# A change to a kernel

A Trainium2 kernel in raw Bass. Each change is traced through the code before it is run; then its result is given, and at the end why.

## The inputs

From the reference program:

~~~python
kernel_name = 'mk_prb_d1_jaxref_r8_92d24f'
~~~

The reference program's inputs, by name, type and shape:

~~~text
L0_attn_x: float32 [2, 1024, 128]
L0_attn_in_proj_w: float32 [4, 384, 128]
L0_attn_in_proj_b: float32 [4, 384]
L0_attn_out_proj_w: float32 [4, 128, 128]
L0_attn_out_proj_b: float32 [4, 128]
L0_attn_ffn1_w: float32 [4, 512, 128]
L0_attn_ffn1_b: float32 [4, 512]
L0_attn_ffn2_w: float32 [4, 128, 512]
L0_attn_ffn2_b: float32 [4, 128]
L0_attn_ln1_w: float32 [4, 128]
L0_attn_ln1_b: float32 [4, 128]
L0_attn_ln2_w: float32 [4, 128]
L0_attn_ln2_b: float32 [4, 128]
L0_attn_final_w: float32 [128]
L0_attn_final_b: float32 [128]
L0_ffn_router_w: float32 [128, 8]
L0_ffn_router_b: float32 [8]
L0_ffn_w1: float32 [8, 128, 512]
L0_ffn_b1: float32 [8, 512]
L0_ffn_w2: float32 [8, 512, 128]
L0_ffn_b2: float32 [8, 128]
~~~

## The kernel

This version passes the check below. Parts that the changes do not touch are left out, as marked.

~~~python
from contextlib import ExitStack
import concourse.bass as bass
from concourse import mybir
F32 = mybir.dt.float32
BF16 = mybir.dt.bfloat16
U32 = mybir.dt.uint32
ALU = mybir.AluOpType
ACT = mybir.ActivationFunctionType
AXX = mybir.AxisListType.X
ds = bass.ds
B, T, D, L, H, F, E = 2, 1024, 128, 4, 16, 512, 8
P = 128
HD = D // H
NT = B * T // P
TB = T // P
G = 4
UN = B * H // G
FT = F // P
ROWS = 64
# ... lines 20 to 23 left out
K_PARTS = (0, 1, 0, 2, 0, 1)
P1_GROUPS = []
for _i in range(TB):
# ... lines 27 to 50 stand in the diff
        def sem(name):
            return ctx.enter_context(nc.semaphore(name))
        def dram(name, shape, dt=F32):
            return nc.dram_tensor(name, shape, dt, kind="Internal").ap()
        PS = ctx.enter_context(nc.psum_tensor("PS", [P, 8, 512], F32))
        kst = dram("kst", [B, H, ROWS, T], BF16)
        qst = dram("qst", [B, H, ROWS, T], BF16)
        onum = dram("onum", [UN, G * HD, T])
        oden = dram("oden", [UN * G, T])
        orec = dram("orec", [UN * G, T])
# ... lines 61 to 68 stand in the diff
        b2e = sb("b2e", [E, D])
        finw = sb("finw", [P, 2, D])
        wA = sb("wA", [P, 3 * D + 4])
        wV = sb("wV", [P, D])
        wR = sb("wR", [P, 2, D])
        wB = sb("wB", [P, D + 2])
        NW = 2 * F + FT
        wE = [sb(f"wE{i}", [P, NW]) for i in range(3)]
        xin = sb("xin", [P, NT, D])
        xr = sb("xr", [P, NT, D])
        acc = sb("acc", [P, NT, D])
        xc = sb("xc", [P, NT, D])
        xn0T = sb("xn0T", [P, B, T])
        xnT = sb("xnT", [P, B, T])
# ... lines 83 to 98 left out
        OT = x32[:, :, 0, :]
        rT = x32[:, :, 1, :]
# ... lines 101 to 103 left out
        Kop = sb("Kop", [P, 2, 2, T], BF16)
        Qop = sb("Qop", [P, 2, 2, T], BF16)
        mx = sb("mx", [P, 2, TB, G, 2])
# ... lines 107 to 109 left out
        mrow = sb("mrow", [G * 3, 2, T], BF16)
        PR = sb("PR", [P, 4, 2, 512])
        osb = sb("osb", [P, 2, 512])
# ... lines 113 to 125 stand in the diff
        c_m = [sem(f"c_m{i}") for i in range(2)]
# ... lines 127 to 135 stand in the diff
        xv = x.rearrange("b (t p) d -> p (b t) d", p=P)
# ... lines 137 to 145 stand in the diff
        @block.sync
# ... lines 147 to 154 stand in the diff
                sp.dma_start(dst, src).then_inc(S["c_const"], 16)
            for b in range(B):
                for dst, src in ((kst, kcov), (qst, qcov)):
                    sp.dma_start(dst[b, :, 6 * HD:ROWS, :].rearrange("h r t -> h (r t)"), src)\
                        .then_inc(S["c_con"], 16)
            sp.wait_ge(S["c_con"], 64)
# ... lines 161 to 167 left out
            def minus_max(U, par):
                sp.wait_ge(S["s_mrow"], U + 1 + CR_M)
                for h in range(G):
                    sp.dma_start(Qop[64 * (h % 2) + MROW:64 * (h % 2) + MROW + 3, par, h // 2, :],
                                 mrow[3 * h:3 * h + 3, par, :]).then_inc(c_m[par], 16)
            def outputs(u, U, qh):
                sp.wait_ge(S["s_oev"], 2 * U + qh + 1 + CR_OEV)
                cols = slice(512 * qh, 512 * qh + 512)
                for h in range(G):
                    sp.dma_start(onum[ds(u, 1), HD * h:HD * h + HD, cols].rearrange("u r t -> (u r) t"),
                                 osb[32 * h:32 * h + HD, qh, :]).then_inc(c_o[qh], 16)
                sp.dma_start(oden[ds(G * u, G), cols], osb[HD:P:32, qh, :]).then_inc(c_o[qh], 16)
            def stage(l, u, par, more):
                U = 8 * l + u
                minus_max(U, par)
                outputs(u, U, 0)
                if more:
                    sp.wait_ge(S["s_s2"], 24 * U + 16)
                    load(u + 2, U, par, 0)
# ... lines 187 to 192 stand in the diff
                for e in range(2):
                    sp.dma_start(wE[e][:, :], moe[ds(2 * l + e, 1), :, :].rearrange("l p n -> (l p) n"))\
                        .then_inc(S["c_wA"], 16)
                for b in range(B):
                    for s, stg, which in ((0, qst, Q_PARTS), (1, kst, K_PARTS)):
                        for part, done in ((0, "s_hi"), (1, "s_mid"), (2, "s_lo")):
                            sp.wait_ge(S[done], 4 * l + 2 * b + s + 1)
# ... lines 200 to 203 left out
                    wait_apart(sp, c_stg[b], 192 * (l + 1))
                    if b == 0:
# ... lines 206 to 208 left out
                        sp.dma_start(wB[:, :], cB[ds(l, 1), :, NW:]
                                     .rearrange("l p n -> (l p) n")).then_inc(S["c_wB"], 16)
                        sp.dma_start(wE[2][:, :], cB[ds(l, 1), :, 0:NW]
                                     .rearrange("l p n -> (l p) n")).then_inc(S["c_wB"], 16)
                        sp.dma_start(wR[:, :, :], rA[ds(l, 1), 1:3, :].to_broadcast([P, 2, D]))\
                            .then_inc(S["c_wB"], 16)
# ... lines 215 to 240 stand in the diff
            sp.wait_ge(S["c_out"], 32)
        @block.gpsimd
        def _(pool):
            pool.memset(mhalf[:, :], -0.5).then_inc(S["s_ms"], 1)
            pool.memset(vbuf[:, :, :, :, :], 1.0).then_inc(S["s_ms"], 1)
            pool.memset(mx[:, :, :, :, :], -3.0e38).then_inc(S["s_ms"], 1)
            pool.wait_ge(S["s_ms"], 3)
            def rstd_of(idx, h):
                pool.wait_ge(S["s_lnve"], idx + 1)
                pool.tensor_tensor(rstd[:, h, :], ve[:, h, :], mhalf[:, :], ALU.pow).then_inc(S["s_lnrs"], 1)
            def split(l, b, s):
                n = 4 * l + 2 * b + s
                pool.wait_ge(S["s_hi"], n + 1)
                pool.tensor_tensor(x32[:, b, s, :], x32[:, b, s, :], parts[:, 0, b, s, :], ALU.subtract)\
                    .then_inc(S["s_r"], 1)
# ... lines 256 to 263 stand in the diff
                                 vsb[:, ds(u, 1), :, :].rearrange("p u k (g e) -> p (u k) g e", g=G))\
                    .then_inc(S["s_vb"], 1)
            def max_parts(U, par):
                wait_apart(pool, S["s_negm"], U + 1)
# ... lines 268 to 276 left out
            def stage(l, u, par):
                U = 8 * l + u
                wait_apart(pool, S["s_pv"], 12 * U + CR_PV)
                values(u + 1, 1 - par)
                max_parts(U + 1, 1 - par)
            for h in range(2):
                rstd_of(h, h)
            with pool.Fori(0, L, 1) as l:
                for h in range(2):
                    rstd_of(4 * l + 2 + h, h)
                for b in range(B):
                    for s in range(2):
                        split(l, b, s)
                wait_apart(pool, S["s_vev"], 2 * l + 2)
                values(0, 0)
# ... lines 292 to 306 stand in the diff
        def _(act):
            act.sem_inc(S["s_exp"], CR_EXP)
# ... lines 309 to 317 stand in the diff
                    act.activation(dst[:, h, :], src, ACT.Identity, scale=w[0], bias=w[1]).then_inc(S["s_lnev"], 1)
            def gelu(l, c):
                m = CH * l + c
                for f in range(FT):
                    act.wait_ge(S["s_h"], 4 * m + f + 1)
# ... lines 323 to 329 stand in the diff
            def exps(U, t):
                n = P2_JOBS[t][3]
                for a in range(2):
                    c = 2 * t + a
                    act.wait_ge(S["s_s2"], 24 * U + c + 1)
                    if a == 0:
                        act.wait_ge(S["s_pv"], 12 * U + t - 1 + CR_PV)
                    act.activation(PR[:, 2 * (t % 2) + a, :, 0:n], PS[:, 2 * (c % 2):2 * (c % 2) + 2, 0:n], ACT.Exp)\
                        .then_inc(S["s_exp"], 1)
            def sums_out(U, qh):
# ... lines 340 to 355 stand in the diff
            act.activation(gT[:, :], PS[0:E, 4:8, :], ACT.Copy).then_inc(S["s_gT"], 1)
# ... lines 357 to 363 stand in the diff
                        act.wait_ge(S["s_q32"], n + 1)
# ... lines 365 to 402 stand in the diff
                    for f in range(FT):
# ... lines 404 to 457 stand in the diff
                                last = pe.matmul(PS[:, 2 * (c % 2) + j, 64 * cc:64 * cc + 64], mk2[rr, cc, :],
                                                 idb[rr, rr], start=False, stop=(cc == 1))
                    last.then_inc(S["s_s2"], 1)
            def p2_values(U, par, t):
                qh, kt, q0, n = P2_JOBS[t]
                if t == 0:
                    pe.wait_ge(S["s_vb"], U + 1)
                if kt == 0:
                    pe.wait_ge(S["s_oev"], 2 * U + qh + CR_OEV)
                pe.wait_ge(S["s_exp"], 24 * U + 2 * t + 2 + CR_EXP)
                for h in range(G):
                    last = pe.matmul(PS[32 * h:32 * h + 32, 4, q0 - 512 * qh:512], vbuf[:, par, kt, h, :],
# ... lines 470 to 479 stand in the diff
                                pe.wait_ge(c_m[par], 64 * (nth + 1))
# ... lines 481 to 500 stand in the diff
                                 start=True, stop=True)
            last.then_inc(S["s_lgp"], 1)
# ... lines 503 to 509 left out
                                 start=True, stop=True)
            last.then_inc(S["s_a0p"], 1)
# ... lines 512 to 518 stand in the diff
                    for s in range(2):
                        if b == 1:
# ... lines 521 to 525 left out
                    for t in range(TB):
                        last = pe.matmul(PS[:, 4 + 2 * b + t // 4, P * (t % 4):P * (t % 4) + P],
                                         xnT[:, b, P * t:P * t + P], wA[:, 2 * D:3 * D], start=True, stop=True)
                    last.then_inc(S["s_v"], 1)
# ... lines 530 to 574 stand in the diff
                for t in range(TB):
                    last = dve.bn_stats(st[:, h, t, :], src[:, TB * h + t, :])
                last.then_inc(S["s_lnst"], 1)
                wait_apart(dve, S["s_lnst"], idx + 1)
                for t in range(TB):
                    last = dve.bn_aggr(mv[:, h, t, :], st[:, h, t, :])
                last.then_inc(S["s_lnag"], 1)
                dve.wait_ge(S["s_lnag"], idx + 1)
                dve.tensor_scalar(ve[:, h, :], mv[:, h, :, 1], EPS, None, ALU.add).then_inc(S["s_lnve"], 1)
            def ln_apply(idx, h, src, dst):
                dve.wait_ge(S["s_lnrs"], idx + 1)
                for t in range(TB):
                    last = dve.tensor_scalar(dst[:, TB * h + t, :], src[:, TB * h + t, :], mv[:, h, t, 0:1],
                                             rstd[:, h, t:t + 1], ALU.subtract, ALU.mult)
                last.then_inc(S["s_lnxc"], 1)
# ... lines 590 to 615 stand in the diff
                    .then_inc(S["s_negm"], 1)
            for h in range(2):
                dve.wait_ge(S["c_x"], 16 * 2)
                ln_stats(h, h, xin, xr)
                ln_apply(h, h, xin, xr)
            dve.wait_ge(S["c_const"], 16 * 9)
            dve.wait_ge(S["s_lgp"], 1)
            dve.tensor_tensor(lg[:, :, :], PS[:, 4, 0:NT * E].rearrange("p (t e) -> p t e", e=E),
                              rb[:, :].unsqueeze(1).to_broadcast([P, NT, E]), ALU.add).then_inc(S["s_lg"], 1)
# ... lines 625 to 639 left out
            for k in range(2):
                dve.tensor_tensor(eq[:, k, :, :], io8[:, :].unsqueeze(1).to_broadcast([P, NT, E]),
                                  i8f[:, :, k:k + 1].to_broadcast([P, NT, E]), ALU.is_equal).then_inc(S["s_g"], 1)
            dve.wait_ge(S["s_g"], 5)
            dve.tensor_tensor(g2[:, :], ge[:, :], g1[:, :], ALU.mult).then_inc(S["s_g"], 1)
# ... lines 645 to 650 left out
            dve.tensor_tensor(gate[:, :, :], eq[:, 0, :, :], eq[:, 1, :, :], ALU.add).then_inc(S["s_gate"], 1)
# ... lines 652 to 655 left out
            dve.wait_ge(S["s_gate"], 1)
            dve.wait_ge(S["s_ms"], 3)
# ... lines 658 to 664 stand in the diff
                for b in range(B):
                    for s in range(2):
                        n = 4 * l + 2 * b + s
                        dve.wait_ge(S["s_qk"], n + 1)
                        dve.tensor_scalar(x32[:, b, s, :], PS[:, 2 * s:2 + 2 * s, :].rearrange("p a n -> p (a n)"),
                                          wA[:, 3 * D + 2 + s:3 * D + 3 + s], QSCALE if s == 0 else 1.0,
                                          ALU.add, ALU.mult).then_inc(S["s_q32"], 1)
                    dve.wait_ge(S["s_v"], 2 * l + b + 1)
                    for a in range(2):
                        last = dve.tensor_tensor(
                            vsb[:, 4 * b:4 * b + 4, 4 * a:4 * a + 4, :].rearrange("p g k e -> p k g e"),
                            PS[:, 4 + 2 * b + a, :].rearrange("p (k g e) -> p k g e", k=4, g=4),
                            wV[:, :].rearrange("p (o g e) -> p o g e", o=1, g=4).to_broadcast([P, 4, 4, G * HD]),
                            ALU.add)
# ... lines 679 to 722 stand in the diff
                dve.wait_ge(S["s_lnxc"], 4 * L + 3 + h)
                o = xc[:, TB * h:TB * h + TB, :]
                for k, (other, op) in enumerate(((finw[:, 0:1, :].to_broadcast([P, TB, D]), ALU.mult),
# ... lines 726 to 728 left out
                    dve.tensor_tensor(o, o, other, op).then_inc(S["s_fin"], 1)
                    dve.wait_ge(S["s_fin"], 4 * h + k + 1)
def bf16_bits(a):
    import numpy as np
    w = np.ascontiguousarray(a, np.float32).view(np.uint32).astype(np.uint64)
    return ((w + 0x7FFF + ((w >> 16) & 1)) >> 16).astype(np.uint16)
def bf16_parts(a, n=3):
# ... lines 736 to 738 left out
    for _ in range(n):
        bits = bf16_bits(r)
        out.append(bits)
        r = r - (bits.astype(np.uint32) << 16).view(np.float32).astype(np.float64)
    return out
# ... lines 744 to 757 stand in the diff
    for h in range(H):
        pos = slopes[h].astype(np.float64) * np.arange(T)
# ... lines 760 to 763 left out
        qcon[h, 0:3] = one
        kcon[h, 3:6] = one
# ... lines 766 to 772 stand in the diff
    import concourse.bacc as _bacc
    from concourse import mybir as _mybir
# ... lines 775 to 783 left out
    layout = dict(
        x=a["a_x"],
        cA=cat([a["a_in_proj_w"].transpose(0, 2, 1), col(a["a_ln1_w"]), col(a["a_ln1_b"]),
                col(bi[:, 0:D]), col(bi[:, D:2 * D])], axis=2),
        rA=_np.stack([bi[:, 2 * D:], a["a_out_proj_b"], a["a_ffn2_b"]], axis=1),
        cB=cat([a["a_ffn1_w"].transpose(0, 2, 1), tiles(a["a_ffn2_w"].transpose(0, 2, 1)),
                a["a_ffn1_b"].reshape(L, FT, P).transpose(0, 2, 1),
                a["a_out_proj_w"].transpose(0, 2, 1), col(a["a_ln2_w"]), col(a["a_ln2_b"])], axis=2),
        moe=cat([a["m_w1"], tiles(a["m_w2"]), a["m_b1"].reshape(E, FT, P).transpose(0, 2, 1)], axis=2),
        router_w=a["m_router_w"],
        rb_b2=cat([_np.pad(a["m_router_b"], (0, D - E))[None], a["m_b2"]], axis=0),
        fin=_np.stack([a["a_final_w"], a["a_final_b"]]),
# ... lines 796 to 807 left out
~~~

## The check

Each version is built for the chip and then run in the instruction-level simulator with its race detector on. The run must end, and the outputs must be finite and agree with the reference within bounds. A version can fail by a data race, a semaphore race, a deadlock, NaN or inf, wrong values, a read of memory that it has not written, or a refusal by the build. The simulator fills memory that was never written with NaN and refuses most reads of bytes that still belong to an earlier tile. The race detector takes semaphore waits and drains, with what follows from them, as order. Queue order serves between TensorE's matmuls and transposes, except in the row-tile case below; on another engine it does not order a compute instruction's write after an earlier compute instruction's read, whatever the distance. It also counts as data races, when nothing orders them, two engines on one PSUM bank and 32-partition quadrant, reads included; two matmuls from different row tiles of one tiling mode into one bank and quadrant; and two Pool instructions in which different Q7 cores both read or both write the same 16 partitions, the cores being counted from each operand's start partition. A wait on an engine's compute instruction covers its earlier compute instructions. Most reads of SBUF or PSUM bytes last written under another tensor's name are refused, padding included.

## Change 1, to the kernel above

~~~diff
--- before.py
+++ after.py
@@ -27,24 +27,17 @@
     for _c in range(1 if _i < 4 else 2):
         P1_GROUPS.append((_i, _c, 512 * _c, min(512, P * (_i + 1) - 512 * _c)))
 P1N = G * len(P1_GROUPS)
-T_AFTER = 3
 P2_JOBS = [(qh, kt, max(512 * qh, P * kt), 512 * (qh + 1) - max(512 * qh, P * kt))
            for qh in range(2) for kt in range(4 * (qh + 1))]
 JOBN = len(P2_JOBS)
 JOB_AFTER = (3, 4, 4, 5, 6, 6, 7, 8, 8, 9, 10, 11)
-CH = 12
-def p1_places(with_turn):
-    places = {}
-    pos = 0
-    for g in range(len(P1_GROUPS)):
-        if with_turn and g == T_AFTER:
-            places["turn"] = pos
-            pos += 1
-        for h in range(G):
-            places[G * g + h] = pos
-            pos += 1
-    return places
-def build(nc, x, cA, rA, cB, moe, router_w, rb_b2, fin, ident, identb, iota, m1, m2, kcon, qcon, out):
+CH = 6
+SCH = 6
+TURN_AFTER = 1
+H_AFTER = (2, 4, 6, 8)
+GELU_AFTER = 9
+DIAG = [kt >= 4 * qh for qh, kt, _, _ in P2_JOBS]
+def build(nc, x, cA, rA, cB, moe, router_w, rb_b2, fin, ident, identb, iota, mask, m2, kcon, qcon, out):
     with ExitStack() as ctx:
         def sb(name, shape, dt=F32):
             return ctx.enter_context(nc.sbuf_tensor(name, shape, dt))
@@ -61,8 +54,8 @@
         idf = sb("idf", [P, P])
         idb = sb("idb", [P, P], BF16)
         io8 = sb("io8", [P, E])
-        mk1 = sb("mk1", [P, 2, P], BF16)
         mk2 = sb("mk2", [P, 2, P], BF16)
+        mkw = sb("mkw", [P, 512])
         mhalf = sb("mhalf", [P, TB])
         rw = sb("rw", [P, E])
         rb = sb("rb", [P, E])
@@ -113,13 +106,13 @@
         den = sb("den", [P, 2, P])
         hb = sb("hb", [P, 2, FT, 512])
         gcur = sb("gcur", [P, 2, NT])
-        names = """c_const c_x c_wA c_wB c_stg0 c_stg1 c_con c_den c_rec c_OT c_out
+        names = """c_const c_x c_wA c_wB c_stg0 c_stg1 c_con c_out
             s_lnst s_lnag s_lnve s_lnrs s_lnxc s_lnT s_lnev
             s_ms s_lgp s_lg s_v8 s_i8 s_gd s_ge s_g s_gate s_gTp s_gT s_a0p s_a0
             s_qk s_q32 s_v s_vev s_hi s_r s_mid s_lo s_bias
             s_p1 s_p1m s_negm s_mpool s_turn s_mrow s_vb
             s_s2 s_exp s_pv s_oev s_rc s_onT s_wo s_woev
-            s_h s_gelu s_y s_yev s_fin""".split()
+            s_h s_gelu s_y s_yev s_sh s_shev s_sg s_sy s_syev s_fin""".split()
         S = {n: sem(n) for n in names}
         c_ldl = [sem(f"c_ldl{i}") for i in range(2)]
         c_ldr = [sem(f"c_ldr{i}") for i in range(2)]
@@ -127,9 +120,12 @@
         c_o = [sem(f"c_o{i}") for i in range(2)]
         s_gc = sem("s_gc")
         passed = sem("passed")
+        c_den = [sem(f"c_den{b}") for b in range(B)]
+        c_rec = [sem(f"c_rec{b}") for b in range(B)]
+        c_OT = [sem(f"c_OT{b}") for b in range(B)]
         c_stg = [S["c_stg0"], S["c_stg1"]]
         ODMA = 16 * 5
-        CR_EXP, CR_PV, CR_OEV, CR_GELU, CR_Y, CR_YEV, CR_M = 2, 2, 1, 4, 2, 4, 1
+        CR_EXP, CR_PV, CR_OEV, CR_GELU, CR_Y, CR_YEV, CR_M, CR_SG, CR_SY = 2, 2, 1, 4, 2, 4, 1, 1, 1
         block = ctx.enter_context(nc.Block())
         kcov = kcon.bitcast(BF16).rearrange("h r t -> h (r t)")
         qcov = qcon.bitcast(BF16).rearrange("h r t -> h (r t)")
@@ -137,9 +133,8 @@
         ov = out.rearrange("b (t p) d -> p (b t) d", p=P)
         kun = kst.rearrange("b (g a j) r t -> (b g) (j r) a t", a=2, j=2)
         qun = qst.rearrange("b (g a j) r t -> (b g) (j r) a t", a=2, j=2)
-        stage_places, first_places = p1_places(True), p1_places(False)
-        turn_bank = 5 + stage_places["turn"] % 3
-        TURN = PS[:, turn_bank, :].bitcast(BF16)[0:3 * G, :]
+        TURN = PS[:, 7, :].bitcast(BF16)[0:3 * G, :]
+        x0 = xn0T[:, :, :].rearrange("p b t -> p (b t)")
         def wait_apart(eng, semaphore, value):
             eng.wait_ge(semaphore, value)
             eng.sem_inc(passed, 1)
@@ -147,8 +142,9 @@
         def _(sp):
             for h in range(2):
                 sp.dma_start(xin[:, TB * h:TB * h + TB, :], xv[:, TB * h:TB * h + TB, :]).then_inc(S["c_x"], 16)
-            for dst, src in ((idf[:, :], ident), (idb[:, :], identb.bitcast(BF16)), (io8[:, :], iota), (mk1[:, :, :], m1.bitcast(BF16)),
-                             (mk2[:, :, :], m2.bitcast(BF16)), (rw[:, :], router_w),
+            for dst, src in ((idf[:, :], ident), (idb[:, :], identb.bitcast(BF16)), (io8[:, :], iota), (mkw[:, :], mask),
+                             (mk2[:, :, :], m2.bitcast(BF16)),
+                             (rw[:, :], router_w),
                              (rb[:, :], rb_b2[0:1, 0:E].to_broadcast([P, E])),
                              (b2e[:, :], rb_b2[1:1 + E, :]),
                              (finw[:, :, :], fin.unsqueeze(0).to_broadcast([P, 2, D]))):
@@ -187,6 +183,18 @@
                     sp.wait_ge(S["s_s2"], 24 * U + 24)
                     load(u + 2, U, par, 1)
                 outputs(u, U, 1)
+            def normaliser(l, b):
+                rows = slice(UN * G // 2 * b, UN * G // 2 * (b + 1))
+                for qh in range(2):
+                    sp.wait_ge(c_o[qh], ODMA * (8 * l + 4 * b + 4) + ODMA)
+                sp.dma_start(den[:, b, :], oden[rows, :].rearrange("h (c n) -> (h c) n", n=P)).then_inc(c_den[b], 16)
+                sp.dma_start(OT[:, b, :], onum[4 * b:4 * b + 4, :, :].rearrange("u r t -> (u r) t"))\
+                    .then_inc(c_OT[b], 16)
+                sp.wait_ge(S["s_rc"], 2 * l + b + 1)
+                sp.dma_start(orec[rows, :].rearrange("h (c n) -> (h c) n", n=P), den[:, b, :])\
+                    .then_inc(c_rec[b], 16)
+                sp.wait_ge(c_rec[b], 16 * l + 16)
+                sp.dma_start(rT[:, b, :], orec[rows, :].unsqueeze(1).to_broadcast([H, HD, T])).then_inc(c_OT[b], 16)
             with sp.Fori(0, L, 1) as l:
                 sp.dma_start(wA[:, :], cA[ds(l, 1), :, :].rearrange("l p n -> (l p) n")).then_inc(S["c_wA"], 16)
                 sp.dma_start(wV[:, :], rA[ds(l, 1), 0, :].to_broadcast([P, D])).then_inc(S["c_wA"], 16)
@@ -215,26 +223,12 @@
                 with sp.Fori(0, UN // 2 - 1, 1) as i:
                     stage(l, 2 * i, 0, True)
                     stage(l, 2 * i + 1, 1, True)
-                stage(l, UN - 2, 0, False)
+                minus_max(8 * l + UN - 2, 0)
+                normaliser(l, 0)
+                outputs(UN - 2, 8 * l + UN - 2, 0)
+                outputs(UN - 2, 8 * l + UN - 2, 1)
                 stage(l, UN - 1, 1, False)
-                for qh in range(2):
-                    sp.wait_ge(c_o[qh], ODMA * (8 * l + 8) + ODMA)
-                for b in range(B):
-                    rows = slice(UN * G // 2 * b, UN * G // 2 * (b + 1))
-                    sp.dma_start(den[:, b, :], oden[rows, :].rearrange("h (c n) -> (h c) n", n=P))\
-                        .then_inc(S["c_den"], 16)
-                    sp.dma_start(OT[:, b, :], onum[4 * b:4 * b + 4, :, :].rearrange("u r t -> (u r) t"))\
-                        .then_inc(S["c_OT"], 16)
-                for b in range(B):
-                    rows = slice(UN * G // 2 * b, UN * G // 2 * (b + 1))
-                    sp.wait_ge(S["s_rc"], 2 * l + b + 1)
-                    sp.dma_start(orec[rows, :].rearrange("h (c n) -> (h c) n", n=P), den[:, b, :])\
-                        .then_inc(S["c_rec"], 16)
-                sp.wait_ge(S["c_rec"], 32 * l + 32)
-                for b in range(B):
-                    rows = slice(UN * G // 2 * b, UN * G // 2 * (b + 1))
-                    sp.dma_start(rT[:, b, :], orec[rows, :].unsqueeze(1).to_broadcast([H, HD, T]))\
-                        .then_inc(S["c_OT"], 16)
+                normaliser(l, 1)
             for h in range(2):
                 sp.wait_ge(S["s_fin"], 4 * h + 4)
                 sp.dma_start(ov[:, TB * h:TB * h + TB, :], xc[:, TB * h:TB * h + TB, :]).then_inc(S["c_out"], 16)
@@ -256,8 +250,9 @@
                 pool.wait_ge(S["s_mid"], n + 1)
                 pool.tensor_tensor(parts[:, 2, b, s, :], x32[:, b, s, :], parts[:, 1, b, s, :], ALU.subtract)\
                     .then_inc(S["s_lo"], 1)
-            def add_bias(row):
-                pool.tensor_tensor(xr[:, :, :], xr[:, :, :], wR[:, row:row + 1, :].to_broadcast([P, NT, D]), ALU.add)\
+            def add_bias(row, h):
+                half = xr[:, TB * h:TB * h + TB, :]
+                pool.tensor_tensor(half, half, wR[:, row:row + 1, :].to_broadcast([P, TB, D]), ALU.add)\
                     .then_inc(S["s_bias"], 1)
             def values(u, par):
                 pool.tensor_copy(vbuf[:, par, :, :, 0:HD],
@@ -292,15 +287,16 @@
                 max_parts(8 * l, 0)
                 pool.wait_ge(S["c_wB"], 48 * (l + 1))
                 pool.wait_ge(S["s_lnxc"], 4 * l + 4)
-                add_bias(0)
+                for h in range(2):
+                    add_bias(0, h)
                 with pool.Fori(0, UN // 2 - 1, 1) as i:
                     stage(l, 2 * i, 0)
                     stage(l, 2 * i + 1, 1)
                 stage(l, UN - 2, 0)
                 for h in range(2):
                     rstd_of(4 * l + 4 + h, h)
-                pool.wait_ge(S["s_lnxc"], 4 * l + 6)
-                add_bias(1)
+                    pool.wait_ge(S["s_lnxc"], 4 * l + 5 + h)
+                    add_bias(1, h)
             for h in range(2):
                 rstd_of(4 * L + 2 + h, h)
         @block.scalar
@@ -309,9 +305,10 @@
             act.sem_inc(S["s_oev"], CR_OEV)
             act.sem_inc(S["s_gelu"], CR_GELU)
             act.sem_inc(S["s_mrow"], CR_M)
-            def ln_out(idx, h, dst, w):
+            act.sem_inc(S["s_sg"], CR_SG)
+            def ln_out(idx, h, bank, dst, w):
                 act.wait_ge(S["s_lnT"], idx + 1)
-                src = PS[:, 4 + 2 * h:6 + 2 * h, :]
+                src = PS[:, bank:bank + 2, :]
                 if w is None:
                     act.activation(dst[:, h, :], src, ACT.Copy).then_inc(S["s_lnev"], 1)
                 else:
@@ -323,7 +320,7 @@
                     if f == 0:
                         act.wait_ge(S["s_y"], m - 1 + CR_Y)
                     act.activation(hb[:, c % 2, f, :], PS[:, f, :], ACT.Gelu,
-                                   bias=wE[c // 4][:, 2 * F + f:2 * F + f + 1]).then_inc(S["s_gelu"], 1)
+                                   bias=wE[min(c, 2)][:, 2 * F + f:2 * F + f + 1]).then_inc(S["s_gelu"], 1)
             def turn_out(U, par):
                 act.wait_ge(S["s_turn"], U + 1)
                 act.activation(mrow[:, par, :], TURN, ACT.Copy).then_inc(S["s_mrow"], 1)
@@ -340,16 +337,21 @@
                 act.wait_ge(S["s_pv"], 12 * U + (4, 12)[qh] + CR_PV)
                 act.wait_ge(c_o[qh], ODMA * U + ODMA)
                 act.activation(osb[:, qh, :], PS[:, 4, :], ACT.Copy).then_inc(S["s_oev"], 1)
-            def stage(l, u, par):
+            def stage(l, u, par, i=None):
                 U = 8 * l + u
                 turn_out(U, par)
                 for t in range(JOBN):
                     exps(U, t)
                     if t == 5:
                         sums_out(U, 0)
+                    if t == GELU_AFTER and i is not None:
+                        m = SCH * l + u
+                        act.wait_ge(S["s_shev"], 4 * m + 4)
+                        act.wait_ge(S["s_sy"], m + CR_SY)
+                        act.activation(hb[:, 1, :, :], hb[:, 0, :, :], ACT.Gelu).then_inc(S["s_sg"], 1)
                 sums_out(U, 1)
             for h in range(2):
-                ln_out(h, h, xn0T, None)
+                ln_out(h, h, 4 + 2 * h, xn0T, None)
             act.wait_ge(S["s_gd"], 1)
             act.activation(ge[:, :], gd[:, :], ACT.Exp).then_inc(S["s_ge"], 1)
             act.wait_ge(S["s_gTp"], 1)
@@ -357,7 +359,7 @@
             with act.Fori(0, L, 1) as l:
                 act.wait_ge(S["c_wA"], 64 * (l + 1))
                 for h in range(2):
-                    ln_out(4 * l + 2 + h, h, xnT, (wA[:, 3 * D:3 * D + 1], wA[:, 3 * D + 1:3 * D + 2]))
+                    ln_out(4 * l + 2 + h, h, 4 + 2 * h, xnT, (wA[:, 3 * D:3 * D + 1], wA[:, 3 * D + 1:3 * D + 2]))
                 for b in range(B):
                     for s in range(2):
                         n = 4 * l + 2 * b + s
@@ -365,38 +367,40 @@
                         act.activation(parts[:, 0, b, s, :], x32[:, b, s, :], ACT.Copy).then_inc(S["s_hi"], 1)
                         act.wait_ge(S["s_r"], n + 1)
                         act.activation(parts[:, 1, b, s, :], x32[:, b, s, :], ACT.Copy).then_inc(S["s_mid"], 1)
-                for c in range(8):
+                for c in range(2):
                     gelu(l, c)
                 with act.Fori(0, UN // 2 - 1, 1) as i:
-                    stage(l, 2 * i, 0)
-                    stage(l, 2 * i + 1, 1)
+                    stage(l, 2 * i, 0, i)
+                    stage(l, 2 * i + 1, 1, i)
                 stage(l, UN - 2, 0)
                 stage(l, UN - 1, 1)
                 act.wait_ge(S["c_wB"], 48 * (l + 1))
                 for h in range(2):
-                    ln_out(4 * l + 4 + h, h, xnT, (wB[:, D:D + 1], wB[:, D + 1:D + 2]))
-                for c in range(8, 12):
-                    gelu(l, c)
+                    ln_out(4 * l + 4 + h, h, 5, xnT, (wB[:, D:D + 1], wB[:, D + 1:D + 2]))
+                    for c in range(2 + 2 * h, 4 + 2 * h):
+                        gelu(l, c)
         @block.tensor
         def _(pe):
             pe.sem_inc(S["s_pv"], CR_PV)
             pe.sem_inc(S["s_y"], CR_Y)
-            def ln_turn(idx, h, src):
+            pe.sem_inc(S["s_sy"], CR_SY)
+            def ln_turn(idx, h, bank, src):
                 pe.wait_ge(S["s_lnxc"], idx + 1)
                 for t in range(TB):
-                    last = pe.transpose(PS[:, 4 + 2 * h + t // 4, P * (t % 4):P * (t % 4) + P], src[:, TB * h + t, :],
+                    last = pe.transpose(PS[:, bank + t // 4, P * (t % 4):P * (t % 4) + P], src[:, TB * h + t, :],
                                         idf[:, :])
                 last.then_inc(S["s_lnT"], 1)
             def expert_h(l, c, src):
                 m = CH * l + c
-                w = wE[c // 4]
-                tok = src[:, (c % 4) // 2, 512 * (c % 2):512 * (c % 2) + 512]
+                w = wE[min(c, 2)]
+                n = 3 if c < 2 else c - 2
+                tok = src[:, n // 2, 512 * (n % 2):512 * (n % 2) + 512]
                 for f in range(FT):
                     pe.wait_ge(S["s_gelu"], 4 * m - 4 + f + 1 + CR_GELU)
                     pe.matmul(PS[:, f, :], w[:, P * f:P * f + P], tok, start=True, stop=True).then_inc(S["s_h"], 1)
             def expert_y(l, c):
                 m = CH * l + c
-                w = wE[c // 4]
+                w = wE[min(c, 2)]
                 pe.wait_ge(S["s_gelu"], 4 * m + 4 + CR_GELU)
                 pe.wait_ge(S["s_yev"], m + CR_YEV)
                 for j in range(4):
@@ -404,54 +408,50 @@
                         last = pe.matmul(PS[:, 4, P * j:P * j + P], hb[:, c % 2, f, P * j:P * j + P],
                                          w[:, F + P * f:F + P * f + P], start=(f == 0), stop=(f == FT - 1))
                 last.then_inc(S["s_y"], 1)
-            def p1_group(U, par, g, places):
+            def p1_group(U, par, g, first=False):
                 i, c, k0, n = P1_GROUPS[g]
-                diag = P * i >= k0 and P * i < k0 + n
                 for h in range(G):
                     k = G * g + h
-                    pos = places[k]
-                    if pos >= 3:
-                        before = next(q for q, p in places.items() if p == pos - 3)
-                        if before == "turn":
-                            pe.wait_ge(S["s_mrow"], U - 1 + 1 + CR_M)
-                        else:
-                            pe.wait_ge(S["s_p1m"], P1N * U + before + 1)
-                    elif "turn" in places:
-                        pe.wait_ge(S["s_negm"], U)
+                    if k >= 2 or not first:
+                        pe.wait_ge(S["s_p1m"], P1N * U + k - 1)
                     a, j = h // 2, h % 2
-                    bank = 5 + pos % 3
                     r = slice(ROWS * j, ROWS * j + MROW)
-                    rr = slice(ROWS * j, ROWS * j + ROWS)
-                    last = pe.matmul(PS[:, bank, 0:n], Qop[r, par, a, P * i:P * i + P], Kop[r, par, a, k0:k0 + n],
-                                     start=True, stop=not diag)
-                    if diag:
-                        for cc in range(2):
-                            o = n - P + 64 * cc
-                            last = pe.matmul(PS[:, bank, o:o + 64], mk1[rr, cc, :], idb[rr, rr],
-                                             start=False, stop=(cc == 1))
-                    last.then_inc(S["s_p1"], 1)
+                    pe.matmul(PS[:, 5 + k % 2, 0:n], Qop[r, par, a, P * i:P * i + P], Kop[r, par, a, k0:k0 + n],
+                              start=True, stop=True).then_inc(S["s_p1"], 1)
             def operands(n, par, half):
                 pe.wait_ge((c_ldl, c_ldr)[half][par], 32 * (n + 1))
-            def turn(U, par, more):
+            def turn(U, par, m):
                 pe.wait_ge(S["s_mpool"], 4 * U + 4)
-                if more:
-                    pe.wait_ge(S["s_p1m"], P1N * U + P1N + 1 +
-                               next(k for k, p in stage_places.items() if p == stage_places["turn"] - 3))
+                if m is not None:
+                    pe.wait_ge(S["s_syev"], m + CR_SY)
                 for i in range(TB):
                     last = pe.transpose(TURN[:, P * i:P * i + P],
                                         mp[:, par, i, :, :].rearrange("p g c -> p (g c)"), idb[:, :])
                 last.then_inc(S["s_turn"], 1)
+            def stage_h(U, m, par, i, f):
+                if f == 0:
+                    pe.wait_ge(S["s_mrow"], U + 1 + CR_M)
+                else:
+                    pe.wait_ge(S["s_shev"], 4 * m + f)
+                pe.matmul(PS[:, 7, :], wE[par][:, P * f:P * f + P], x0[:, ds(512 * i, 512)],
+                          start=True, stop=True).then_inc(S["s_sh"], 1)
+            def stage_y(m, par):
+                pe.wait_ge(S["s_sg"], m + 1 + CR_SG)
+                for j in range(4):
+                    for f in range(FT):
+                        last = pe.matmul(PS[:, 7, P * j:P * j + P], hb[:, 1, f, P * j:P * j + P],
+                                         wE[par][:, F + P * f:F + P * f + P], start=(f == 0), stop=(f == FT - 1))
+                last.then_inc(S["s_sy"], 1)
             def p2_scores(U, par, t):
                 qh, kt, q0, n = P2_JOBS[t]
                 for a in range(2):
                     c = 2 * t + a
                     pe.wait_ge(S["s_exp"], 24 * U + c - 1 + CR_EXP)
-                    diag = P * kt >= 512 * qh
                     for j in range(2):
                         rr = slice(ROWS * j, ROWS * j + ROWS)
                         last = pe.matmul(PS[:, 2 * (c % 2) + j, 0:n], Kop[rr, par, a, P * kt:P * kt + P],
-                                         Qop[rr, par, a, q0:q0 + n], start=True, stop=not diag)
-                    if diag:
+                                         Qop[rr, par, a, q0:q0 + n], start=True, stop=not DIAG[t])
+                    if DIAG[t]:
                         for cc in range(2):
                             for j in range(2):
                                 rr = slice(ROWS * j, ROWS * j + ROWS)
@@ -470,10 +470,21 @@
                                      PR[:, 2 * (t % 2) + h // 2, h % 2, 0:n],
                                      start=(kt == 0), stop=(kt == 4 * qh + 3))
                 last.then_inc(S["s_pv"], 1)
-            def stage(l, u, par, nth, more):
+            def stage(l, u, par, nth, i=None, more=True, m_turn=None):
                 U = 8 * l + u
+                m = SCH * l + u
                 nxt = nth + par
-                def jobs(g):
+                for g in range(len(P1_GROUPS)):
+                    if more:
+                        if g == 0:
+                            operands(nxt, 1 - par, 0)
+                        if g == 4:
+                            operands(nxt, 1 - par, 1)
+                        p1_group(U + 1, 1 - par, g)
+                    if g == TURN_AFTER:
+                        turn(U, par, m if i is not None else m_turn)
+                    if i is not None and g in H_AFTER:
+                        stage_h(U, m, par, i, H_AFTER.index(g))
                     for t in range(JOBN):
                         if JOB_AFTER[t] == g:
                             if t == 0:
@@ -481,20 +492,21 @@
                             p2_scores(U, par, t)
                             if t >= 1:
                                 p2_values(U, par, t - 1)
-                for g in range(len(P1_GROUPS)):
-                    if g == T_AFTER:
-                        turn(U, par, more)
-                    if more:
-                        if g == 0:
-                            operands(nxt, 1 - par, 0)
-                        if g == 4:
-                            operands(nxt, 1 - par, 1)
-                        p1_group(U + 1, 1 - par, g, stage_places)
-                    jobs(g)
+                    if not more and g == 6:
+                        attention_out(l, 0)
+                if i is not None:
+                    stage_y(m, par)
                 p2_values(U, par, JOBN - 1)
+            def attention_out(l, b):
+                pe.wait_ge(S["c_wB"], 48 * (l + 1))
+                pe.wait_ge(S["s_onT"], 2 * l + b + 1)
+                for t in range(TB):
+                    last = pe.matmul(PS[:, 5 + t // 4, P * (t % 4):P * (t % 4) + P],
+                                     OT[:, b, P * t:P * t + P], wB[:, 0:D], start=True, stop=True)
+                last.then_inc(S["s_wo"], 1)
             pe.wait_ge(S["c_const"], 16 * 9)
             for h in range(2):
-                ln_turn(h, h, xr)
+                ln_turn(h, h, 4 + 2 * h, xr)
             pe.wait_ge(S["s_lnev"], 2)
             for t in range(NT):
                 last = pe.matmul(PS[:, 4, E * t:E * t + E], xn0T[:, t // TB, P * (t % TB):P * (t % TB) + P], rw[:, :],
@@ -512,7 +524,7 @@
             pe.wait_ge(S["s_a0"], 1)
             with pe.Fori(0, L, 1) as l:
                 for h in range(2):
-                    ln_turn(4 * l + 2 + h, h, xc)
+                    ln_turn(4 * l + 2 + h, h, 4 + 2 * h, xc)
                 pe.wait_ge(S["c_wA"], 64 * (l + 1))
                 for b in range(B):
                     pe.wait_ge(S["s_lnev"], 4 * l + 3 + b)
@@ -530,45 +542,36 @@
                 pe.wait_ge(S["s_vev"], 2 * l + 2)
                 pe.wait_ge(S["s_q32"], 4 * l + 4)
                 expert_h(l, 0, xn0T)
-                for c in range(1, 4):
-                    expert_h(l, c, xn0T)
-                    expert_y(l, c - 1)
                 operands(4 * l, 0, 0)
-                for c in range(4, 8):
-                    expert_h(l, c, xn0T)
-                    for g in range(3 * (c - 4), 3 * (c - 4) + 3):
-                        if g == 4:
-                            operands(4 * l, 0, 1)
-                        p1_group(8 * l, 0, g, first_places)
-                    expert_y(l, c - 1)
-                expert_y(l, 7)
-                wait_apart(pe, S["s_yev"], 12 * l + 8 + CR_YEV)
+                for g in range(len(P1_GROUPS)):
+                    if g == 4:
+                        operands(4 * l, 0, 1)
+                        expert_y(l, 0)
+                        expert_h(l, 1, xn0T)
+                    p1_group(8 * l, 0, g, first=True)
+                    if g == 8:
+                        expert_y(l, 1)
+                pe.wait_ge(S["s_p1m"], P1N * (8 * l + 1))
+                wait_apart(pe, S["s_yev"], CH * l + 2 + CR_YEV)
                 with pe.Fori(0, UN // 2 - 1, 1) as i:
-                    stage(l, 2 * i, 0, 4 * l + i, True)
-                    stage(l, 2 * i + 1, 1, 4 * l + i, True)
-                stage(l, UN - 2, 0, 4 * l + 3, True)
-                stage(l, UN - 1, 1, 4 * l + 3, False)
+                    stage(l, 2 * i, 0, 4 * l + i, i)
+                    stage(l, 2 * i + 1, 1, 4 * l + i, i)
+                stage(l, UN - 2, 0, 4 * l + 3, m_turn=SCH * l + SCH)
+                stage(l, UN - 1, 1, 4 * l + 3, more=False)
                 pe.wait_ge(S["s_oev"], 16 * l + 16 + CR_OEV)
-                pe.wait_ge(S["c_wB"], 48 * (l + 1))
-                for b in range(B):
-                    pe.wait_ge(S["s_onT"], 2 * l + b + 1)
-                    for t in range(TB):
-                        last = pe.matmul(PS[:, 2 * b + t // 4, P * (t % 4):P * (t % 4) + P],
-                                         OT[:, b, P * t:P * t + P], wB[:, 0:D], start=True, stop=True)
-                    last.then_inc(S["s_wo"], 1)
                 for h in range(2):
-                    ln_turn(4 * l + 4 + h, h, xc)
-                pe.wait_ge(S["s_lnev"], 4 * l + 5)
-                expert_h(l, 8, xnT)
-                for c in range(9, 12):
-                    if c == 10:
-                        pe.wait_ge(S["s_lnev"], 4 * l + 6)
-                    expert_h(l, c, xnT)
-                    expert_y(l, c - 1)
-                expert_y(l, 11)
+                    if h == 1:
+                        attention_out(l, 1)
+                    ln_turn(4 * l + 4 + h, h, 5, xc)
+                    pe.wait_ge(S["s_lnev"], 4 * l + 5 + h)
+                    expert_h(l, 2 + 2 * h, xnT)
+                    expert_h(l, 3 + 2 * h, xnT)
+                    expert_y(l, 2 + 2 * h)
+                    expert_y(l, 3 + 2 * h)
         @block.vector
         def _(dve):
             dve.sem_inc(S["s_yev"], CR_YEV)
+            dve.sem_inc(S["s_syev"], CR_SY)
             for qh in range(2):
                 dve.sem_inc(c_o[qh], ODMA)
             def ln_stats(idx, h, src, dst):
@@ -590,26 +593,45 @@
             def expert_out(l, c):
                 m = CH * l + c
                 dve.wait_ge(S["s_y"], m + 1 + CR_Y)
-                if c < 8:
-                    dve.wait_ge(S["s_yev"], m - 3 + CR_YEV)
+                if c < 2:
+                    dve.wait_ge(S["s_yev"], m + CR_YEV)
                     for j in range(4):
-                        t = 4 * (c % 4) + j
+                        t = 12 + j
                         last = dve.scalar_tensor_tensor(out=acc[:, t, :], in0=PS[:, 4, P * j:P * j + P],
-                                                        scalar=gcur[:, c // 4, t:t + 1], in1=acc[:, t, :],
+                                                        scalar=gcur[:, c, t:t + 1], in1=acc[:, t, :],
                                                         op0=ALU.mult, op1=ALU.add)
                 else:
-                    t = 4 * (c % 4)
+                    t = 4 * (c - 2)
                     last = dve.tensor_tensor(xr[:, t:t + 4, :], PS[:, 4, :].rearrange("p (t d) -> p t d", t=4),
                                              xr[:, t:t + 4, :], ALU.add)
                 last.then_inc(S["s_yev"], 1)
+            def stage_h_out(m, par, f):
+                dve.wait_ge(S["s_sh"], 4 * m + f + 1)
+                if f == 0:
+                    dve.wait_ge(S["s_sg"], m + CR_SG)
+                dve.tensor_scalar(hb[:, 0, f, :], PS[:, 7, :], wE[par][:, 2 * F + f:2 * F + f + 1], None, ALU.add)\
+                    .then_inc(S["s_shev"], 1)
+            def stage_y_out(m, par, i):
+                dve.wait_ge(S["s_sy"], m + 1 + CR_SY)
+                dve.wait_ge(S["s_syev"], m + CR_SY)
+                for j in range(4):
+                    a = acc[:, ds(4 * i + j, 1), :].rearrange("p t d -> p (t d)")
+                    last = dve.scalar_tensor_tensor(out=a, in0=PS[:, 7, P * j:P * j + P],
+                                                    scalar=gcur[:, par, ds(4 * i + j, 1)], in1=a,
+                                                    op0=ALU.mult, op1=ALU.add)
+                last.then_inc(S["s_syev"], 1)
             def maxima(U, par, g):
                 i, c, k0, n = P1_GROUPS[g]
                 for h in range(G):
                     k = G * g + h
-                    dve.wait_ge(S["s_p1"], P1N * U + k + 1)
-                    bank = 5 + places[k] % 3
-                    dve.tensor_reduce(mx[:, par, i, h, c:c + 1], PS[:, bank, 0:n], AXX, ALU.max)\
-                        .then_inc(S["s_p1m"], 1)
+                    chunk = PS[:, 5 + k % 2, 0:n]
+                    if k0 + n == P * (i + 1):
+                        wait_apart(dve, S["s_p1"], P1N * U + k + 1)
+                        dve.tensor_tensor_reduce(chunk, chunk, mkw[:, 512 - n:512], 1.0, -3.0e38, ALU.add, ALU.max,
+                                                 mx[:, par, i, h, c:c + 1]).then_inc(S["s_p1m"], 1)
+                    else:
+                        dve.wait_ge(S["s_p1"], P1N * U + k + 1)
+                        dve.tensor_reduce(mx[:, par, i, h, c:c + 1], chunk, AXX, ALU.max).then_inc(S["s_p1m"], 1)
             def neg_max(U, par):
                 dve.wait_ge(S["s_p1m"], P1N * U + P1N)
                 dve.tensor_reduce(negm[:, par, :, :], mx[:, par, :, :, :], AXX, ALU.max, negate=True)\
@@ -658,7 +680,7 @@
             with dve.Fori(0, L, 1) as l:
                 for h in range(2):
                     if h == 0:
-                        dve.wait_ge(S["s_yev"], 12 * l + CR_YEV)
+                        dve.wait_ge(S["s_yev"], CH * l + CR_YEV)
                     ln_stats(4 * l + 2 + h, h, xr, xc)
                     ln_apply(4 * l + 2 + h, h, xr, xc)
                 dve.wait_ge(S["c_wA"], 64 * (l + 1))
@@ -679,44 +701,54 @@
                     last.then_inc(S["s_vev"], 1)
                 dve.tensor_copy(gcur[:, :, :], gate[:, :, ds(2 * l, 2)].rearrange("p t e -> p e t")).then_inc(s_gc, 1)
                 dve.wait_ge(s_gc, l + 1)
-                places = first_places
-                for c in range(3):
-                    expert_out(l, c)
-                for c in range(4, 8):
-                    for g in range(3 * (c - 4), 3 * (c - 4) + 3):
-                        maxima(8 * l, 0, g)
-                    expert_out(l, c - 1)
+                for g in range(len(P1_GROUPS)):
+                    maxima(8 * l, 0, g)
+                    if g == 5:
+                        expert_out(l, 0)
+                    if g == 10:
+                        expert_out(l, 1)
                 neg_max(8 * l, 0)
-                expert_out(l, 7)
-                places = stage_places
-                def stage(u, par):
+                def stage(u, par, i=None):
+                    m = SCH * l + u
                     for g in range(len(P1_GROUPS)):
                         maxima(8 * l + u + 1, 1 - par, g)
+                        if i is not None and g in H_AFTER:
+                            stage_h_out(m, par, H_AFTER.index(g))
+                        if i is None and g == 3:
+                            reciprocals(0)
                     neg_max(8 * l + u + 1, 1 - par)
+                    if i is not None:
+                        stage_y_out(m, par, i)
+                def reciprocals(b):
+                    dve.wait_ge(c_den[b], 16 * l + 16)
+                    dve.reciprocal(den[:, b, :], den[:, b, :]).then_inc(S["s_rc"], 1)
+                def attention_out(b):
+                    half = xr[:, TB * b:TB * b + TB, :]
+                    dve.wait_ge(S["s_wo"], 2 * l + b + 1)
+                    dve.wait_ge(S["s_bias"], 4 * l + b + 1)
+                    dve.tensor_tensor(half, PS[:, 5:7, :].rearrange("p a (t d) -> p (a t) d", d=D), half, ALU.add)\
+                        .then_inc(S["s_woev"], 1)
+                    dve.wait_ge(S["s_woev"], 2 * l + b + 1)
+                    ln_stats(4 * l + 4 + b, b, xr, xc)
+                    ln_apply(4 * l + 4 + b, b, xr, xc)
+                def normalise(b):
+                    dve.wait_ge(c_OT[b], 32 * l + 32)
+                    dve.tensor_tensor(OT[:, b, :], OT[:, b, :], rT[:, b, :], ALU.mult).then_inc(S["s_onT"], 1)
                 with dve.Fori(0, UN // 2 - 1, 1) as i:
-                    stage(2 * i, 0)
-                    stage(2 * i + 1, 1)
+                    stage(2 * i, 0, i)
+                    stage(2 * i + 1, 1, i)
                 stage(UN - 2, 0)
-                dve.wait_ge(S["c_den"], 32 * l + 32)
+                normalise(0)
+                attention_out(0)
+                reciprocals(1)
+                normalise(1)
                 for b in range(B):
-                    dve.reciprocal(den[:, b, :], den[:, b, :]).then_inc(S["s_rc"], 1)
-                dve.wait_ge(S["c_OT"], 64 * l + 64)
-                for b in range(B):
-                    dve.tensor_tensor(OT[:, b, :], OT[:, b, :], rT[:, b, :], ALU.mult).then_inc(S["s_onT"], 1)
-                dve.wait_ge(S["s_bias"], 2 * l + 1)
-                for b in range(B):
-                    dve.wait_ge(S["s_wo"], 2 * l + b + 1)
-                    dve.tensor_tensor(xr[:, TB * b:TB * b + TB, :],
-                                      PS[:, 2 * b:2 * b + 2, :].rearrange("p a (t d) -> p (a t) d", d=D),
-                                      xr[:, TB * b:TB * b + TB, :], ALU.add).then_inc(S["s_woev"], 1)
-                for h in range(2):
-                    dve.wait_ge(S["s_woev"], 2 * l + h + 1)
-                    ln_stats(4 * l + 4 + h, h, xr, xc)
-                    ln_apply(4 * l + 4 + h, h, xr, xc)
-                dve.wait_ge(S["s_bias"], 2 * l + 2)
-                for c in range(8, 12):
-                    expert_out(l, c)
-            dve.wait_ge(S["s_yev"], 12 * L + CR_YEV)
+                    dve.wait_ge(S["s_bias"], 4 * l + 3 + b)
+                    for c in range(2 + 2 * b, 4 + 2 * b):
+                        expert_out(l, c)
+                    if b == 0:
+                        attention_out(1)
+            dve.wait_ge(S["s_yev"], CH * L + CR_YEV)
             for h in range(2):
                 ln_stats(4 * L + 2 + h, h, xr, xc)
                 ln_apply(4 * L + 2 + h, h, xr, xc)
@@ -744,14 +776,12 @@
 def constants():
     import numpy as np
     one = bf16_bits(1.0)
-    big = -1.0e30
-    r = np.arange(64)
-    m1 = np.zeros((2, 64, 2, P), np.float32)
+    pos = np.arange(P)
+    mask = np.zeros((P, 512), np.float32)
+    mask[:, 512 - P:] = np.where(pos[None, :] > pos[:, None], -1.0e30, 0.0)
     m2 = np.zeros((2, 64, 2, P), np.float32)
     for c in range(2):
-        pos = 64 * c + r[:, None]
-        m1[:, :, c, :] = np.where(pos > np.arange(P)[None, :], big, 0.0)
-        m2[:, :, c, :] = np.where(np.arange(P)[None, :] > pos, big, 0.0)
+        m2[:, :, c, :] = np.where(pos[None, :] > 64 * c + pos[:64, None], -1.0e30, 0.0)
     kcon = np.zeros((H, 16, T), np.uint16)
     qcon = np.zeros((H, 16, T), np.uint16)
     slopes = (2.0 ** (-0.5 * np.arange(1, H + 1))).astype(np.float32)
@@ -766,7 +796,7 @@
         kcon[h, 8:11] = one
     return dict(ident=np.eye(P, dtype=np.float32), identb=bf16_bits(np.eye(P)),
                 iota=np.tile(np.arange(E, dtype=np.float32), (P, 1)),
-                m1=bf16_bits(m1.reshape(P, 2, P)), m2=bf16_bits(m2.reshape(P, 2, P)),
+                mask=mask, m2=bf16_bits(m2.reshape(P, 2, P)),
                 kcon=kcon.reshape(H, 16, T), qcon=qcon.reshape(H, 16, T))
 def kernel(**inputs):
     import numpy as _np
~~~

### Trace

1. Hunks in order.
 - Constants: `CH = 6`, `SCH = 6`, `TURN_AFTER`, `H_AFTER`, `GELU_AFTER`, `DIAG`; `p1_places` removed.
 - Buffers: `mk1` (512 B) becomes `mkw` (2048 B). Semaphores `s_sh s_shev s_sg s_sy s_syev` are new, and `c_den`, `c_rec`, `c_OT` exist per b. `TURN` moves to bank 7.
 - SP: `normaliser(l, b)`, with b=0 placed inside unit 6.
 - Pool: `add_bias` in halves.
 - ACT: `ln_out` takes a bank; one Gelu in each looped stage.
 - PE: p1 on banks 5 and 6 without mask matmuls; `stage_h`/`stage_y` on bank 7; `attention_out` on banks 5-6.
 - DVE: masked max through `tensor_tensor_reduce`; `stage_h_out`, `stage_y_out`, new tail order.
 - Host: `mask` replaces `m1`; `m2` rewritten.

2. Constants. `m2` compares column with `64 * c + pos[:64, None]`, the old values. `mask` holds -1e30 in its last 128 columns where key > query. A chunk takes the mask if `k0 + n == P * (i + 1)`: i=3,c=0 gives 512=512; i=4,c=0 gives 512≠640; i=4,c=1 has n=128. `mkw[:, 512 - n:512]` thus puts the triangle on the chunk's last 128 keys. The list still has nine const DMAs, matching `16 * 9`, and DVE waits for that before any maxima. Space grows by 1.5 KiB. The binding of `mask` lies partly in left-out lines.

3. Operands of the new max: in0 and out are fp32 PSUM, in1 is SBUF, so one PSUM input and a 4-byte write. The Trainium skill allows both. Bank 5 or 6 is overwritten in place; does the next matmul wait? k waits `s_p1m >= P1N*U + k - 1`, which is k-2 done. At k=0 that is 48U-1, the previous unit's k=46, on bank 5; k=1 gives k=47, bank 6. In the first phase k<2 has no wait, but PE has passed `s_vev` 2l+2, so the V reads are over. Bank k%2 equals row half j, so row tiles never share a bank without a wait.

4. Bank 7. `turn(U)` waits `s_syev >= m + 1`; the out of m-1 leaves m+1. Unit 6 uses 6l+6, so all six outs are done. Unit 7 has no such wait: could it overwrite turn(6) while ACT reads it? PE waited on `c_m[0]` before unit 6's first scores, and those DMAs follow `s_mrow` of unit 6; closed. `stage_h` f=0 waits `s_mrow` U+2, exactly turn_out(U); f>0 waits `s_shev` 4m+f. `stage_y` waits `s_sg` m+2, and that Gelu waited `s_shev` 4m+4.

5. hb reuse. DVE writes `hb[:, 0]` for m after `s_sg` m+1, the Gelu of m-1. At m=6l the last reader is `expert_y(l,0)`, covered by `s_y` in `expert_out`. ACT writes `hb[:, 1]` after `s_sy` m+1; at m=6l the reader is `expert_y(l,1)`, and DVE passed its `s_y` before raising `s_shev`. After the loop `gelu(l,2)` writes `hb[:, 0]`, which ACT itself read: queue order does not serve. It first waits on `s_h` of a PE matmul issued after `stage_y`, which waited for `s_sg`; that orders it.

6. Token coverage. Looped stages i=0..2 do tokens 512i for both experts (par), `acc` tiles 4i+j; c=0,1 do n=3, tiles 12..15. Gates `gcur[:, par]` and `gcur[:, c]` agree with `wE[par]` and `wE[min(c, 2)]`. The dense FFN has c=2..5, n=c-2, tiles 4(c-2). Successive adds on one `acc` tile wait `s_syev` m+1 or `s_yev` m+4, each the preceding out.

7. Counts with CH=6. `gelu` c=3 waits `s_y` 6l+4, which is y(c=1) with credit 2. At m=6(l+1) it waits 6l+7, y(c=4), the last reader of slot 0. `expert_h` waits the Gelu of m-1, slice f. `expert_y` waits the out of m-1. PE issues h(2), h(3), y(2), y(3); gelu(3) needs only y(1), so no circle arises.

8. Early normaliser. Can its `c_o` wait be met by a later unit's increments? `sums_out` for U waits `ODMA * U + ODMA`, so unit 5's output DMAs are issued only when units up to 4 are complete. SP has passed unit 5's `s_oev`; the value for units 0..3 (credit included, 80(8l+4)+80) is already certain. No semaphore race. OT over `x32[:, 0, 0]`: SP waited `s_hi`, `s_mid`, `s_lo` for every slice, after the readers. `c_OT[b]` is awaited at its full 32l+32.

9. Is there a cycle at unit 6? SP waits `s_rc`; DVE gives it after maxima g=3. Those need PE groups 0..3 and `turn(6)` at g=1, which need the unit-7 load (issued in stage 5) and outs finished before DVE enters the stage. SP issues minus_max(6) first, for which turn(6) suffices. Then DVE does groups 4..11, `neg_max`, `normalise(0)`, and waits `s_wo`. PE raises it in stage 7 at g=6 once `s_onT` arrives. Unit 7's ACT output waits for unit 6's DMAs, issued after normaliser(0). All progress.

10. Looped stage progress: ACT's Gelu after job 9 needs `stage_h` f=3 at g=8 and its DVE add. PE's group 8 precedes both; job 10 needs exps only through t=9, which precede the Gelu. `stage_y` comes after job 11's scores, whose exp 20 waits only for that Gelu. No loop.

11. Banks 5-6 in the tail. `attention_out(l,0)` waits `s_onT`, issued after every DVE max read. `ln_turn` waits `s_lnxc`, after DVE's read. `attention_out(l,1)` comes after PE's `s_lnev` 4l+5, so ACT has left the banks. Banks 0-3 for h(2): the last values waited for all 24 exps; bank 4 has `s_oev` 16l+17.

12. xr. Pool raises `s_bias` four times a layer; DVE waits 4l+1, 4l+2, then 4l+3, 4l+4. Pool's second add on half h waits `s_lnxc` 4l+5+h, after DVE's reads of that half. DVE order (attention 0, c=2,3, attention 1, c=4,5) matches PE's and ACT's.

13. Reloads: at the next layer's top SP overwrites `wE[0..1]`. It has passed `s_rc` 2l+2, after every `stage_y_out`, so PE and DVE readers are finished. Lines before the `wB`, `wR`, `wE[2]` loads are partly left out, but printed `s_hi`/`s_mid`/`s_lo` waits of layer l+1 imply the prior tail is done. `den`, `orec`: SP waits `c_rec` itself and `c_OT` chains through DVE, closed.

14. Weighing: no printed line leaves a race, a cycle or a wrong count. The riskiest access is the in-place PSUM write of the masked max, closed by `pe.wait_ge(S["s_p1m"], P1N * U + k - 1)`; next is the early `c_o` wait, closed by `act.wait_ge(c_o[qh], ODMA * U + ODMA)`. What remains is builder acceptance of `tensor_tensor_reduce` and the unseen binding. The forecast is a pass.

Verdict before the run: it passes the check (chance of passing: 80 in 100).

### Result

The version passed the check.

## Why change 1 passed

A near version failed with a data race:

~~~text
PsumBankConflict: PSUM bank conflict (core 0): PE WRITE(PS) and the earlier DVE WRITE(PS) both use PSUM bank 5, partitions 0-31, and nothing orders them: the earlier instruction is DVE instruction #323 and engine PE is only synchronized with DVE instructions through #322.
[cut]
~~~

From that version to this one:

~~~diff
--- before.py
+++ after.py
@@ -409,9 +409,9 @@
                                          w[:, F + P * f:F + P * f + P], start=(f == 0), stop=(f == FT - 1))
                 last.then_inc(S["s_y"], 1)
-            def p1_group(U, par, g):
+            def p1_group(U, par, g, first=False):
                 i, c, k0, n = P1_GROUPS[g]
                 for h in range(G):
                     k = G * g + h
-                    if k >= 2:
+                    if k >= 2 or not first:
                         pe.wait_ge(S["s_p1m"], P1N * U + k - 1)
                     a, j = h // 2, h % 2
@@ -549,5 +549,5 @@
                         expert_y(l, 0)
                         expert_h(l, 1, xn0T)
-                    p1_group(8 * l, 0, g)
+                    p1_group(8 * l, 0, g, first=True)
                     if g == 8:
                         expert_y(l, 1)
~~~

PE now writes the causal first-pass scores only to banks 5 and 6. DVE's `tensor_tensor_reduce` writes each diagonal chunk back in place, and with the same two banks in every unit a unit's first two matmuls can meet the previous unit's last two maxima.

`if k >= 2 or not first:` keeps `pe.wait_ge(S["s_p1m"], P1N * U + k - 1)` on them. With 12 groups and `P1N` = 48, k=0 waits for 48U-1, the previous unit's k=46 on bank 5. k=1 waits for 48U, its k=47 on bank 6.

The near version waited only for `k >= 2`. The previous unit's k=47 had waited for 46 reductions, through k=45, so k=46 stayed open. The message fits: PE and an earlier DVE write on bank 5, with PE synchronized through #322 and the write being #323. That #323 is k=46 and the PE write a later unit's k=0 is likely, since the message names no k. The bank rule is in the check and in the Trainium skill's PSUM page.

With `first=True` the skipped waits are replaced. `pe.wait_ge(S["s_vev"], 2 * l + 2)` covers DVE's V reads, and DVE's earlier work with them. `pe.wait_ge(S["s_p1m"], P1N * (8 * l + 1))` covers unit 8l before the loop.

On a chip. No chip run of this version is shown, and a pass in the simulator leaves that open.

The trace in hindsight. The forecast was right. Step 3 decided it: its counts 48U-1 (k=46, bank 5) and 48U (k=47, bank 6) are the ones the near version lacked at a unit's start. Step 10 is false in "whose exp 20 waits only for that Gelu": that exp also has `s_s2` at 24U+21 and `s_pv` at 12U+11, meaning nine value jobs done. Both are issued by PE before job 11, so there is still no cycle. The pass settles step 14's open doubts, builder acceptance of `tensor_tensor_reduce` and the binding of `mask`, which steps 2 and 14 left to unseen lines. Step 12 gives DVE's `s_bias` waits in a wrong order: the code waits for 4l+1, 4l+3, 4l+2, then 4l+4. Pool's add 4l+3 needs only `s_lnxc` 4l+5, which DVE has already raised, so there is no cycle. Step 13 left part of the lines before the `wB`, `wR` and `wE[2]` loads unseen and rested on the printed `s_hi`, `s_mid` and `s_lo` waits, which suffice.

To carry over. When a rotation of PSUM banks runs on from one unit to the next, check that the first matmul on each bank waits for the previous unit's last access there, above all when a reader now also writes in place.
